# A change to a kernel

A Trainium2 kernel in raw Bass. Each change is traced through the code before it is run; then its result is given, and at the end why.

## The inputs

From the reference program:

~~~python
kernel_name = 'mk_dlrm_tower_d1_rec_r8_cd48e0'
~~~

The reference program's inputs, by name, type and shape:

~~~text
r_dense_features: float32 [512, 128]
ids: int32 [512, 26]
tbl_0: float32 [12500, 128]
tbl_1: float32 [125000, 128]
tbl_2: float32 [1250, 128]
tbl_3: float32 [1000, 128]
tbl_4: float32 [1250, 128]
tbl_5: float32 [12500, 128]
tbl_6: float32 [1000, 128]
tbl_7: float32 [1000, 128]
tbl_8: float32 [12500, 128]
tbl_9: float32 [1250, 128]
tbl_10: float32 [1250, 128]
tbl_11: float32 [12500, 128]
tbl_12: float32 [1250, 128]
tbl_13: float32 [1000, 128]
tbl_14: float32 [1000, 128]
tbl_15: float32 [1000, 128]
tbl_16: float32 [1250, 128]
tbl_17: float32 [1000, 128]
tbl_18: float32 [12500, 128]
tbl_19: float32 [12500, 128]
tbl_20: float32 [1250, 128]
tbl_21: float32 [12500, 128]
tbl_22: float32 [1250, 128]
tbl_23: float32 [12500, 128]
tbl_24: float32 [1000, 128]
tbl_25: float32 [1250, 128]
W_top1: float32 [607, 512]
b_top1: float32 [512]
W_top2: float32 [512, 256]
b_top2: float32 [256]
W_top3: float32 [256, 1]
~~~

## The kernel

This version passes the check below.

~~~python
from contextlib import ExitStack
import concourse.bass as bass
import numpy as np
from concourse import mybir
ALU = mybir.AluOpType
ACT = mybir.ActivationFunctionType
F32 = mybir.dt.float32
BF16 = mybir.dt.bfloat16
F16 = mybir.dt.float16
I32 = mybir.dt.int32
U32 = mybir.dt.uint32
P = 128
D = 128
BATCH = 512
TILES = BATCH // P
N_TABLES = 26
HOT_TABLES = [3, 6, 7, 13, 14, 15, 17, 24]
N_HOT = len(HOT_TABLES)
GATHERED = [t for t in range(N_TABLES) if t not in HOT_TABLES]
N_GATHERED = len(GATHERED)
TABLE_ROWS = {table: rows for rows, named in (
    (12500, [0, 5, 8, 11, 18, 19, 21, 23]), (125000, [1]), (1250, [2, 4, 9, 10, 12, 16, 20, 22, 25])) for table in named}
FIRST_ROW = [sum(TABLE_ROWS[t] for t in GATHERED[:n]) for n in range(N_GATHERED)]
SLOTS = N_TABLES + 1
FIRST_GATHERED = 1 + N_HOT
SLOT_FEATURE = [0] + [1 + t for t in HOT_TABLES] + [1 + t for t in GATHERED]
HOT_ROWS = 1000
HOT_CHUNKS = 8
HOT_PADDED = P * HOT_CHUNKS
HALVES = 2
HALF_CHUNKS = HOT_CHUNKS // HALVES
TABLE_RING = 3
ROWS_RING = 3
SIDE = SLOTS - 1
QUADS = 4
QUAD = 32
UNITS = 4
UNIT = P // UNITS
UNIT_GROUPS = P // (UNITS * QUADS)
BLOCKS = [(0, 0, 4), (1, 4, 9), (2, 9, 16), (3, 16, SIDE)]
CHUNKS = len(BLOCKS)
def block_rows(block):
    chunk, first, end = block
    return (end - first) * (SIDE - first)
assert max(block_rows(block) for block in BLOCKS) <= P
assert [left for _, first, end in BLOCKS for left in range(first, end)] == list(range(SIDE))
HALF = P // 2
JOBS = [(t * P, P) for t in range(TILES - 1)] + [((TILES - 1) * P, HALF), ((TILES - 1) * P + HALF, HALF)]
LAST_JOB = len(JOBS) - 1
ACT_LAST_BLOCKS = [BLOCKS[1], BLOCKS[3]]
SP_LAST_BLOCKS = [BLOCKS[0], BLOCKS[2]]
H1, H2 = 512, 256
H1_TILES, H2_TILES = H1 // P, H2 // P
FIRST_WARM_UP, NEXT_WARM_UP, LAST_WARM_UP = 5, 2, 4
RESULTS = [(0, 3), (3, 5)]
def whole_tile(t):
    return [(n, 1, t * P, P) for n in range(N_GATHERED)]
LAST_TILE = (
    [(n, 2, JOBS[3][0], HALF) for n in range(0, N_GATHERED, 2)]
    + [(0, 2, JOBS[4][0], HALF)]
    + [(n, 4, JOBS[4][0], UNIT) for n in range(2, N_GATHERED, 4)]
    + [(n, 4, JOBS[4][0] + UNIT, UNIT) for n in range(2, N_GATHERED, 4)]
)
GATHERS = [whole_tile(t) for t in range(TILES - 1)] + [LAST_TILE]
assert all(len(tile) == N_GATHERED and all(k * b == P for _, k, _, b in tile) for tile in GATHERS)
TURN_SIZES = [[4, 4, 4, 4, 2]] * (TILES - 1) + [[4, 4, 1, 1, 4, 2, 2]]
TURNS = [(t, sum(sizes[:q]), sum(sizes[:q + 1])) for t, sizes in enumerate(TURN_SIZES) for q in range(len(sizes))]
HOT_TURNS = 10
def turn_samples(at):
    t, first, end = TURNS[at]
    _, _, s, b = GATHERS[t][first]
    assert all(g[2:] == (s, b) for g in GATHERS[t][first:end])
    return s, b
def turns_before(end_sample):
    return 1 + max(at for at in range(len(TURNS)) if turn_samples(at)[0] < end_sample)
ORDER = [
    ("hot", 0), ("spread", 4), ("spread", 5), ("hot", 1), ("spread", 6), ("spread", 7), ("turn", 0), ("hot", 2),
    ("turn", 1), ("hot", 3), ("turn", 2), ("hot", 4), ("turn", 3), ("turn", 4), ("hot", 5), ("turn", 5), ("hot", 6),
    ("turn", 6), ("hot", 7), ("turn", 7),
    ("gram", 0, 0, 4), ("turn", 8), ("turn", 9), ("gram", 1, 0, 4), ("dense", 0), ("turn", 10), ("mlp1", 0),
    ("turn", 11), ("mlp2", 0), ("dense", 1), ("mlp1", 1), ("turn", 12), ("turn", 13), ("turn", 14), ("gram", 2, 0, 4),
    ("turn", 15), ("mlp2", 1), ("dense", 2), ("mlp1", 2), ("turn", 16), ("turn", 17), ("gram", 3, 0, 2),
    ("mlp2", 2), ("turn", 18), ("turn", 19), ("gram", 3, 2, 3), ("mlp3", 0), ("dense", 3), ("turn", 20), ("turn", 21),
    ("gram", 3, 3, 4), ("pairs", 4), ("mlp1", 3), ("mlp2", 3), ("dense", 4), ("warm",), ("mlp1", 4), ("mlp2", 4),
    ("mlp3", 1),
]
def dve_turns(at):
    return at >= HOT_TURNS and at % 2 == 1
def pair_row(a, b):
    a, b = min(a, b), max(a, b)
    return D + a * (SLOTS - 1) - a * (a - 1) // 2 + (b - a - 1)
def build(nc, dense_t, ids, ids_pick, row_table, hot_tables, w1_pairs, w1_dense, w2, w3, b1, b2, ident, y):
    with ExitStack() as ctx:
        def sb(name, shape, dt):
            return ctx.enter_context(nc.sbuf_tensor(name, shape, dt))
        def psum(name, shape, dt=F32):
            return ctx.enter_context(nc.psum_tensor(name, shape, dt))
        def sem(name):
            return ctx.enter_context(nc.semaphore(name))
        vec = sb("vec", [P, BATCH, QUAD], F32)
        rows = sb("rows", [P, ROWS_RING, N_GATHERED, D], F32)
        ids_sb = sb("ids_sb", [P, TILES + 1, N_GATHERED], I32)
        last_ids = sb("last_ids", [P, N_GATHERED], I32)
        hot_ids_h = sb("hot_ids_h", [N_HOT + 1, BATCH], F16)
        hot_ids_f = sb("hot_ids_f", [P, N_HOT, BATCH], F16)
        one_hot = sb("one_hot", [P, 2, HOT_CHUNKS, BATCH], BF16)
        table = sb("table", [P, TABLE_RING, HOT_CHUNKS * D], F32)
        rest1 = sb("rest1", [P, 2, HOT_CHUNKS * D], F32)
        rest2 = sb("rest2", [P, 2, HOT_CHUNKS * D], BF16)
        gram_sb = sb("gram_sb", [SIDE, 2, SIDE, P], F32)
        pair = sb("pair", [P, 2, CHUNKS, P], F32)
        warm = sb("warm", [P, BATCH], BF16)
        dense_sb = sb("dense_sb", [P, BATCH], F32)
        w1p = sb("w1p", [P, CHUNKS, H1], F32)
        w1d = sb("w1d", [P, 2, H1], F32)
        w1s = w1d[:, 0, :]
        w2_sb = sb("w2_sb", [P, H1_TILES, H2], F32)
        small = sb("small", [P, H2_TILES + H1_TILES + H2_TILES], F32)
        w3_sb = small[:, 0:H2_TILES]
        b1_sb = small[:, H2_TILES:H2_TILES + H1_TILES]
        b2_sb = small[:, H2_TILES + H1_TILES:]
        ident_sb = sb("ident_sb", [P, P], F32)
        h1_sb = sb("h1_sb", [P, 2, H1_TILES, P], F32)
        h2_sb = sb("h2_sb", [P, H2_TILES, BATCH], F32)
        ids_pick_sb = h1_sb[0:N_HOT + 1, :, :, :].rearrange("p t m b -> p (t m b)").bitcast(I32)
        hot_ids_sb = ids_pick_sb[:, 0:BATCH]
        pick_sb = ids_pick_sb[:, BATCH:].bitcast(F16).rearrange("p (i m) -> p i m", m=P)
        y_sb = sb("y_sb", [1, BATCH], F32)
        turn_ps = psum("turn_ps", [P, 2, 512])
        hot_ps = psum("hot_ps", [P, 2, BATCH])
        gram_ps = psum("gram_ps", [P, 2, 512])
        h1_ps = psum("h1_ps", [P, 2, 512])
        ids_in = sem("ids_in")
        ids_pick_in = sem("ids_pick_in")
        hot_ids_half = sem("hot_ids_half")
        ids_spread = sem("ids_spread")
        table_in = [sem(f"table_in{i}") for i in range(N_HOT)]
        ident_in = sem("ident_in")
        dense_in = sem("dense_in")
        w1d_in = sem("w1d_in")
        w1p_in = sem("w1p_in")
        pairs_in = [{block: sem(f"pairs_in{j}_{block[0]}") for block in BLOCKS} for j in range(len(JOBS))]
        mlp_in = sem("mlp_in")
        rows_in = [sem(f"rows_in{at}") for at in range(len(TURNS))]
        last_ids_set = sem("last_ids_set")
        warm_set = sem("warm_set")
        dense_set = sem("dense_set")
        pad_set = sem("pad_set")
        w1_summed = sem("w1_summed")
        ids_cast = sem("ids_cast")
        hot_ready = sem("hot_ready")
        rest1_ready = sem("rest1_ready")
        rest2_ready = sem("rest2_ready")
        hot_done = sem("hot_done")
        hot_out = sem("hot_out")
        turn_done = sem("turn_done")
        act_turned = sem("act_turned")
        dve_turned = sem("dve_turned")
        gram_done = sem("gram_done")
        act_pairs = sem("act_pairs")
        dve_pairs = sem("dve_pairs")
        h1_low_done = sem("h1_low_done")
        h1_high_done = sem("h1_high_done")
        act_h1 = sem("act_h1")
        dve_h1 = sem("dve_h1")
        h2_low_done = sem("h2_low_done")
        h2_high_done = sem("h2_high_done")
        act_h2 = sem("act_h2")
        dve_h2 = sem("dve_h2")
        mlp3_done = sem("mlp3_done")
        y_set = sem("y_set")
        y_stored = sem("y_stored")
        def h1_tile(j, m):
            at = (m % 2) * P
            return h1_ps[:, m // 2, at:at + JOBS[j][1]]
        def spread_ids(i):
            return [gram_ps, h1_ps, turn_ps, gram_ps][i // 2][:, i % 2, :]
        def h1_kept(j, m):
            return h1_sb[:, j % 2, m, 0:JOBS[j][1]]
        def h2_tile(j, m):
            return hot_ps[:, m, 0:JOBS[j][1]]
        def h2_kept(j, m):
            first, n = JOBS[j]
            return h2_sb[:, m, first:first + n]
        def result_samples(p):
            return JOBS[RESULTS[p][0]][0], sum(JOBS[RESULTS[p][1] - 1])
        def y_row(p):
            first, end = result_samples(p)
            return hot_ps[0:1, 0, P:P + end - first]
        def gram_slot(t, u):
            return (t * UNITS + u) % 2
        def turned(engine, n, of=None):
            if of is None or not dve_turns(of):
                engine.wait_ge(act_turned, sum(not dve_turns(i) for i in range(n)))
            if of is None or dve_turns(of):
                if any(dve_turns(i) for i in range(n)):
                    engine.wait_ge(dve_turned, sum(dve_turns(i) for i in range(n)))
        def turn_copy(copy, at):
            t, first, end = TURNS[at]
            s, b = turn_samples(at)
            slot = FIRST_GATHERED + GATHERS[t][first][0]
            n = (end - first) * P // b
            return copy(vec[:, s:s + b, slot:slot + n],
                        turn_ps[:, at % 2, 0:n * b].rearrange("d (n b) -> d b n", b=b))
        def pairs_moved(engine, j, chunk):
            engine.wait_ge(pairs_in[j][BLOCKS[chunk]], 16)
        def pair_rows(j, c):
            first, n = JOBS[j]
            return pair[0:block_rows(BLOCKS[c]), first // P % 2, c, first % P:first % P + n]
        def move_pairs(engine, j, blocks):
            first, n = JOBS[j]
            t = first // P
            engine.wait_ge(act_pairs, (first + n) // UNIT)
            engine.wait_ge(dve_pairs, (first + n) // UNIT)
            if t >= 2:
                engine.wait_ge(h1_high_done, t - 1)
            for block in blocks:
                c, left, left_end = block
                engine.dma_start(pair_rows(j, c), gram_sb[left:left_end, t % 2, left:SIDE, first % P:first % P + n]
                                 ).then_inc(pairs_in[j][block], 16)
        def gram_first(t, u, half):
            return t * P + u * UNIT + half * (UNIT // 2)
        def gram_copy(copy, t, u, j):
            half, second = j // 2, j % 2
            src = gram_ps[QUAD * j:QUAD * j + SIDE, gram_slot(t, u), 0:UNIT_GROUPS * 2 * SIDE]
            src = src.rearrange("f (g r) -> f r g", r=2 * SIDE)[:, second * SIDE:(second + 1) * SIDE, :]
            at = gram_first(0, u, half)
            return copy(gram_sb[0:SIDE, t % 2, :, at:at + 2 * UNIT_GROUPS].rearrange(
                "f r (g b) -> f r g b", b=2)[:, :, :, second], src)
        def high_half(x):
            return x.bitcast(BF16).rearrange("p (n h) -> p n h", h=2)[:, :, 1]
        block = ctx.enter_context(nc.Block())
        @block.sync
        def _(sp):
            sp.dma_start(ids_sb[:, :, :], ids).then_inc(ids_in, 16)
            for i in range(N_HOT):
                if i >= TABLE_RING:
                    sp.wait_ge(hot_done, i - TABLE_RING + 1)
                    sp.wait_ge(rest1_ready, HALVES * (i - TABLE_RING + 1))
                sp.dma_start(table[:, i % TABLE_RING, :], hot_tables[i].rearrange("(p c) d -> p (c d)", c=HOT_CHUNKS)
                             ).then_inc(table_in[i], 16)
                if i == 1:
                    sp.dma_start(ident_sb[:, :], ident).then_inc(ident_in, 16)
                if i == 2:
                    sp.dma_start(dense_sb[:, :], dense_t).then_inc(dense_in, 16)
                    sp.dma_start(w1d[:, :, :], w1_dense).then_inc(w1d_in, 16)
                if i == 3:
                    sp.dma_start(w1p[:, :, :], w1_pairs).then_inc(w1p_in, 16)
                    sp.dma_start(w2_sb[:, :, :], w2.rearrange("(c p) m -> p c m", p=P)).then_inc(mlp_in, 16)
                if i == 4:
                    sp.dma_start(small[:, 0:H2_TILES], w3).then_inc(mlp_in, 16)
                    sp.dma_start(small[:, H2_TILES:H2_TILES + H1_TILES], b1).then_inc(mlp_in, 16)
                    sp.dma_start(small[:, H2_TILES + H1_TILES:], b2).then_inc(mlp_in, 16)
            for j in range(LAST_JOB):
                move_pairs(sp, j, BLOCKS)
            move_pairs(sp, LAST_JOB, SP_LAST_BLOCKS)
            sp.wait_ge(y_set, len(RESULTS))
            sp.dma_start(y, y_sb[:, :]).then_inc(y_stored, 16)
            sp.wait_ge(y_stored, 16)
        @block.gpsimd
        def _(pool):
            pool.wait_ge(ids_in, 16)
            for at, (t, first, end) in enumerate(TURNS):
                if t >= ROWS_RING:
                    pool.wait_ge(turn_done, sum(turn[0] <= t - ROWS_RING for turn in TURNS))
                for n in range(first, end):
                    if t < TILES - 1:
                        pool.indirect_dma_start(
                            rows[:, t % ROWS_RING, n, :], None, row_table,
                            bass.IndirectOffsetOnAxis(ids_sb[:, t, n:n + 1].bitcast(U32), 0),
                            element_offset=FIRST_ROW[GATHERS[t][n][0]] * D,
                        ).then_inc(rows_in[at], 16)
                    else:
                        if n == 0:
                            pool.wait_ge(last_ids_set, 1)
                        pool.indirect_dma_start(
                            rows[:, t % ROWS_RING, n, :], None, row_table,
                            bass.IndirectOffsetOnAxis(last_ids[:, n:n + 1].bitcast(U32), 0),
                        ).then_inc(rows_in[at], 16)
        @block.tensor
        def _(pe):
            def hot(i):
                pe.wait_ge(table_in[i], 16)
                if i >= 2:
                    pe.wait_ge(hot_out, i - 1)
                parts = [high_half(table[:, i % TABLE_RING, :]), high_half(rest1[:, i % 2, :]), rest2[:, i % 2, :]]
                ready = [None, rest1_ready, rest2_ready]
                for n in range(3):
                    high = parts[n].rearrange("p (c d) -> p c d", d=D)
                    for c in range(HOT_CHUNKS):
                        if n == 0:
                            pe.wait_ge(hot_ready, i * HOT_CHUNKS + c + 1)
                        elif c % HALF_CHUNKS == 0:
                            pe.wait_ge(ready[n], HALVES * i + c // HALF_CHUNKS + 1)
                        mm = pe.matmul(hot_ps[:, i % 2, :], high[:, c, :], one_hot[:, i % 2, c, :],
                                       start=(n == 0 and c == 0), stop=(n == 2 and c == HOT_CHUNKS - 1))
                    if i == 0 and n == 0:
                        spread(2)
                        spread(3)
                mm.then_inc(hot_done, 1)
            def turn(at):
                t, first, end = TURNS[at]
                if at == 0:
                    pe.wait_ge(ident_in, 16)
                    pe.wait_ge(ids_cast, N_HOT)
                pe.wait_ge(rows_in[at], 16 * (end - first))
                if at >= 2:
                    turned(pe, at - 1, at - 2)
                for n in range(first, end):
                    mm = pe.transpose(turn_ps[:, at % 2, (n - first) * P:(n - first + 1) * P], rows[:, t % ROWS_RING, n, :],
                                      ident_sb[:, :])
                mm.then_inc(turn_done, 1)
            def grams_read(n):
                pe.wait_ge(act_pairs, n)
                pe.wait_ge(dve_pairs, n)
            def gram(t, first, end):
                turned(pe, turns_before(t * P + end * UNIT))
                if t == 0:
                    pe.wait_ge(hot_out, N_HOT)
                    pe.wait_ge(dense_set, 1)
                    pe.wait_ge(pad_set, 1)
                for u in range(first, end):
                    if t * UNITS + u >= 2:
                        grams_read(t * UNITS + u - 1)
                    for g in range(UNIT_GROUPS):
                        for half in range(2):
                            at = gram_first(t, u, half) + 2 * g
                            mm = pe.matmul(gram_ps[2 * QUAD * half:2 * QUAD * (half + 1), gram_slot(t, u),
                                                   g * 2 * SIDE:(g + 1) * 2 * SIDE],
                                           vec[:, at:at + 2, :].rearrange("d b s -> d (b s)"),
                                           vec[:, at:at + 2, 1:SLOTS], start=True, stop=True)
                    mm.then_inc(gram_done, 1)
            def dense(j):
                first, n = JOBS[j]
                if j == 0:
                    pe.wait_ge(w1_summed, 1)
                else:
                    pe.wait_ge(act_h1, j)
                    pe.wait_ge(dve_h1, j)
                for m in range(H1_TILES):
                    pe.matmul(h1_tile(j, m), w1s[:, m * P:(m + 1) * P], dense_sb[:, first:first + n],
                              start=(m % 2 == 0), stop=False, skip_group_check=True)
            def mlp1(j):
                if j == 0:
                    pe.wait_ge(w1p_in, 16)
                def add(m, c):
                    used = block_rows(BLOCKS[c])
                    return pe.matmul(h1_tile(j, m), w1p[0:used, c, m * P:(m + 1) * P], pair_rows(j, c),
                                     start=False, stop=(c == CHUNKS - 1), skip_group_check=True)
                alone = CHUNKS - 1 if j == LAST_JOB else 0
                for c in range(alone):
                    pairs_moved(pe, j, c)
                    for m in range(H1_TILES):
                        add(m, c)
                for c in range(alone, CHUNKS):
                    pairs_moved(pe, j, c)
                for m in range(H1_TILES):
                    for c in range(alone, CHUNKS):
                        mm = add(m, c)
                    if m == 1:
                        mm.then_inc(h1_low_done, 1)
                mm.then_inc(h1_high_done, 1)
            def mlp2(j):
                if j == 0:
                    pe.wait_ge(mlp_in, 64)
                else:
                    pe.wait_ge(act_h2, j)
                    pe.wait_ge(dve_h2, j)
                    if j == RESULTS[1][0]:
                        pe.wait_ge(y_set, 1)
                def add(m, c):
                    return pe.matmul(h2_tile(j, m), w2_sb[:, c, m * P:(m + 1) * P],
                                     h1_kept(j, c), start=(c == 0), stop=(c == H1_TILES - 1))
                pe.wait_ge(act_h1, j + 1)
                for c in (0, 1):
                    add(0, c)
                    add(1, c)
                pe.wait_ge(dve_h1, j + 1)
                add(0, 2)
                add(0, 3).then_inc(h2_low_done, 1)
                add(1, 2)
                add(1, 3).then_inc(h2_high_done, 1)
            def mlp3(p):
                first, end = result_samples(p)
                def add(c):
                    return pe.matmul(y_row(p), w3_sb[:, c:c + 1], h2_sb[:, c, first:end],
                                     start=(c == 0), stop=(c == H2_TILES - 1))
                pe.wait_ge(act_h2, RESULTS[p][1])
                add(0)
                pe.wait_ge(dve_h2, RESULTS[p][1])
                add(1).then_inc(mlp3_done, 1)
            def spread(i):
                if i >= 6:
                    pe.wait_ge(ids_cast, i - 5)
                pe.matmul(spread_ids(i), pick_sb[:, i, :], hot_ids_h[:, :], start=True, stop=True
                          ).then_inc(ids_spread, 1)
            def warm_up(n, bank):
                for _ in range(n):
                    pe.matmul(bank, warm[:, 0:P], warm[:, :], start=True, stop=True)
            def keep_warm():
                warm_up(LAST_WARM_UP, turn_ps[:, 0, :])
            def pairs(j):
                pass
            pe.wait_ge(warm_set, 1)
            warm_up(FIRST_WARM_UP, hot_ps[:, 1, :])
            pe.wait_ge(hot_ids_half, 1)
            spread(0)
            spread(1)
            warm_up(NEXT_WARM_UP, hot_ps[:, 1, :])
            steps = {"hot": hot, "spread": spread, "turn": turn, "gram": gram, "pairs": pairs,
                     "dense": dense, "mlp1": mlp1, "mlp2": mlp2, "mlp3": mlp3,
                     "warm": keep_warm}
            for name, *args in ORDER:
                steps[name](*args)
        @block.scalar
        def _(act):
            act.dma_start(ids_pick_sb, ids_pick).then_inc(ids_pick_in, 16)
            def spread(i):
                act.wait_ge(ids_spread, i + 1)
                act.copy(hot_ids_f[:, i, :], spread_ids(i)).then_inc(ids_cast, 1)
            act.wait_ge(warm_set, 1)
            act.activation(y_sb[0:1, 0:1], warm[0:1, 0:1], ACT.Identity)
            for i in range(4):
                spread(i)
            for n in range(SLOTS, QUAD):
                last_pad = act.copy(vec[:, :, n], warm[:, :])
            last_pad.then_inc(pad_set, 1)
            def hot(i):
                act.wait_ge(hot_done, i + 1)
                act.copy(vec[:, :, 1 + i], hot_ps[:, i % 2, :]).then_inc(hot_out, 1)
            def turn(at):
                if not dve_turns(at):
                    act.wait_ge(turn_done, at + 1)
                    turn_copy(act.copy, at).then_inc(act_turned, 1)
            def gram(t, first, end):
                for u in range(first, end):
                    act.wait_ge(gram_done, t * UNITS + u + 1)
                    if t >= 2 and u == 0:
                        for c in range(CHUNKS):
                            pairs_moved(act, t - 2, c)
                    for j in (0, 1):
                        last = gram_copy(act.copy, t, u, j)
                    last.then_inc(act_pairs, 1)
            def pairs(j):
                move_pairs(act, j, ACT_LAST_BLOCKS)
            def keep_warm():
                pass
            def mlp1(j):
                act.wait_ge(h1_low_done, j + 1)
                if j == 0:
                    act.wait_ge(mlp_in, 64)
                if j >= 2:
                    act.wait_ge(h2_high_done, j - 1)
                for m in (0, 1):
                    last = act.activation(h1_kept(j, m), h1_tile(j, m), ACT.Relu, bias=b1_sb[:, m:m + 1])
                last.then_inc(act_h1, 1)
            def dense(j):
                pass
            def mlp2(j):
                act.wait_ge(h2_low_done, j + 1)
                act.activation(h2_kept(j, 0), h2_tile(j, 0), ACT.Relu, bias=b2_sb[:, 0:1]).then_inc(act_h2, 1)
            def mlp3(p):
                act.wait_ge(mlp3_done, p + 1)
                first, end = result_samples(p)
                act.copy(y_sb[:, first:end], y_row(p)).then_inc(y_set, 1)
            steps = {"hot": hot, "spread": spread, "turn": turn, "gram": gram, "pairs": pairs,
                     "dense": dense, "mlp1": mlp1, "mlp2": mlp2, "mlp3": mlp3,
                     "warm": keep_warm}
            for name, *args in ORDER:
                steps[name](*args)
        @block.vector
        def _(dve):
            def prepare_hot(i):
                dve.wait_ge(ids_cast, i + 1)
                if i >= 2:
                    dve.wait_ge(hot_done, i - 1)
                for c in range(HOT_CHUNKS):
                    dve.tensor_scalar(one_hot[:, i % 2, c, :], hot_ids_f[:, i, :], float(c), None,
                                      ALU.is_equal).then_inc(hot_ready, 1)
                dve.wait_ge(table_in[i], 16)
                for h in range(HALVES):
                    part = slice(h * HALF_CHUNKS * D, (h + 1) * HALF_CHUNKS * D)
                    whole = table[:, i % TABLE_RING, part]
                    dve.tensor_tensor(rest1[:, i % 2, part], whole, high_half(whole), ALU.subtract
                                      ).then_inc(rest1_ready, 1)
                for h in range(HALVES):
                    part = slice(h * HALF_CHUNKS * D, (h + 1) * HALF_CHUNKS * D)
                    dve.wait_ge(rest1_ready, HALVES * i + h + 1)
                    whole = rest1[:, i % 2, part]
                    dve.tensor_tensor(rest2[:, i % 2, part], whole, high_half(whole), ALU.subtract
                                      ).then_inc(rest2_ready, 1)
            def hot(i):
                if i + 2 < N_HOT:
                    prepare_hot(i + 2)
                if i == 1:
                    dve.wait_ge(dense_in, 16)
                    dve.tensor_copy(vec[:, :, 0], dense_sb[:, :]).then_inc(dense_set, 1)
                    dve.wait_ge(w1d_in, 16)
                    dve.tensor_tensor(w1s[:, :], w1d[:, 0, :], w1d[:, 1, :], ALU.add).then_inc(w1_summed, 1)
                    dve.wait_ge(ids_in, 16)
                    dve.tensor_tensor(last_ids[:, :], ids_sb[:, TILES - 1, :], ids_sb[:, TILES, :], ALU.add
                                      ).then_inc(last_ids_set, 1)
            def turn(at):
                if dve_turns(at):
                    dve.wait_ge(turn_done, at + 1)
                    turn_copy(dve.tensor_copy, at).then_inc(dve_turned, 1)
            def gram(t, first, end):
                for u in range(first, end):
                    dve.wait_ge(gram_done, t * UNITS + u + 1)
                    if t >= 2 and u == 0:
                        for c in range(CHUNKS):
                            pairs_moved(dve, t - 2, c)
                    for j in (2, 3):
                        last = gram_copy(dve.tensor_copy, t, u, j)
                    last.then_inc(dve_pairs, 1)
            def pairs(j):
                pass
            def spread(i):
                pass
            def keep_warm():
                pass
            def mlp1(j):
                dve.wait_ge(h1_high_done, j + 1)
                if j == 0:
                    dve.wait_ge(mlp_in, 64)
                if j >= 2:
                    dve.wait_ge(h2_high_done, j - 1)
                for m in (2, 3):
                    last = dve.tensor_scalar(h1_kept(j, m), h1_tile(j, m), b1_sb[:, m:m + 1], 0.0, ALU.add, ALU.max)
                last.then_inc(dve_h1, 1)
            def dense(j):
                pass
            def mlp2(j):
                dve.wait_ge(h2_high_done, j + 1)
                dve.tensor_scalar(h2_kept(j, 1), h2_tile(j, 1), b2_sb[:, 1:2], 0.0, ALU.add, ALU.max
                                  ).then_inc(dve_h2, 1)
            def mlp3(p):
                pass
            dve.memset(warm[:, :], 0.0).then_inc(warm_set, 1)
            dve.wait_ge(ids_pick_in, 16)
            dve.tensor_copy(hot_ids_h[:, :], hot_ids_sb).then_inc(hot_ids_half, 1)
            prepare_hot(0)
            prepare_hot(1)
            steps = {"hot": hot, "spread": spread, "turn": turn, "gram": gram, "pairs": pairs,
                     "dense": dense, "mlp1": mlp1, "mlp2": mlp2, "mlp3": mlp3,
                     "warm": keep_warm}
            for name, *args in ORDER:
                steps[name](*args)
def kernel(**inputs):
    import concourse.bacc as bacc
    from concourse.bass_utils import run_bass_kernel_spmd
    a = {k: np.asarray(v) for k, v in inputs.items()}
    w1 = a["W_top1"]
    w1_pairs = np.zeros((P, CHUNKS, H1), np.float32)
    for c, first, end in BLOCKS:
        for left in range(first, end):
            for right in range(left, SIDE):
                w1_pairs[(left - first) * (SIDE - first) + right - first, c] = w1[
                    pair_row(SLOT_FEATURE[left], SLOT_FEATURE[right + 1])]
    hot_ids = np.concatenate([a["ids"][:, HOT_TABLES].T, np.ones((1, BATCH), np.int32)]).astype(np.int32)
    pick = np.zeros((N_HOT + 1, N_HOT, P), np.float16)
    pick[range(N_HOT), range(N_HOT)] = 1
    pick[N_HOT] = -HOT_CHUNKS * np.arange(P)
    ids = np.zeros((P, TILES + 1, N_GATHERED), np.int32)
    for t in range(TILES):
        for n, (table, k, s, b) in enumerate(GATHERS[t]):
            ids[:, t, n] = a["ids"][s:s + b, GATHERED[table:table + k]].T.reshape(P)
    for n, (table, k, _, b) in enumerate(LAST_TILE):
        ids[:, TILES, n] = np.repeat(FIRST_ROW[table:table + k], b)
    arrays = {
        "dense_t": a["r_dense_features"].T,
        "ids": ids,
        "ids_pick": np.concatenate([hot_ids, pick.reshape(N_HOT + 1, -1).view(np.int32)], axis=1),
        "w1_pairs": w1_pairs,
        "w1_dense": np.stack([w1[0:D], w1[-D:]], axis=1),
        "w2": a["W_top2"],
        "w3": a["W_top3"].reshape(H2_TILES, P).T,
        "b1": a["b_top1"].reshape(H1_TILES, P).T,
        "b2": a["b_top2"].reshape(H2_TILES, P).T,
        "ident": np.eye(P, dtype=np.float32),
    }
    arrays["row_table"] = np.concatenate([a[f"tbl_{t}"] for t in GATHERED])
    for t in HOT_TABLES:
        arrays[f"tbl_{t}"] = np.zeros((HOT_PADDED, D), np.float32)
        arrays[f"tbl_{t}"][:HOT_ROWS] = a[f"tbl_{t}"]
    arrays = {k: np.ascontiguousarray(v) for k, v in arrays.items()}
    nc = bacc.Bacc("TRN2", target_bir_lowering=False, num_devices=1)
    aps = {k: nc.dram_tensor(k, v.shape, mybir.dt.from_np(v.dtype), kind="ExternalInput").ap()
           for k, v in arrays.items()}
    y = nc.dram_tensor("y", (BATCH, 1), F32, kind="ExternalOutput").ap()
    build(nc, aps["dense_t"], aps["ids"], aps["ids_pick"], aps["row_table"],
          [aps[f"tbl_{t}"] for t in HOT_TABLES], aps["w1_pairs"], aps["w1_dense"], aps["w2"], aps["w3"],
          aps["b1"], aps["b2"], aps["ident"], y.rearrange("b o -> o b"))
    r = run_bass_kernel_spmd(nc, [arrays], core_ids=[0])
    return r.results[0]["y"]
~~~

## The check

Each version is built for the chip and then run in the instruction-level simulator with its race detector on. The run must end, and the outputs must be finite and agree with the reference within bounds. A version can fail by a data race, a semaphore race, a deadlock, NaN or inf, wrong values, a read of memory that it has not written, or a refusal by the build. The simulator fills memory that was never written with NaN and refuses most reads of bytes that still belong to an earlier tile.

## Change 1, to the kernel above

~~~diff
--- before.py
+++ after.py
@@ -37,29 +37,31 @@
 UNITS = 4
 UNIT = P // UNITS
 UNIT_GROUPS = P // (UNITS * QUADS)
-BLOCKS = [(0, 0, 4), (1, 4, 9), (2, 9, 16), (3, 16, SIDE)]
+BLOCKS = [(0, 0, 16, 18, SIDE), (1, 0, 16, 10, 18), (2, 0, 10, 0, 10), (3, 16, SIDE, 16, SIDE)]
 CHUNKS = len(BLOCKS)
 def block_rows(block):
-    chunk, first, end = block
-    return (end - first) * (SIDE - first)
+    _, left, left_end, right, right_end = block
+    return (left_end - left) * (right_end - right)
 assert max(block_rows(block) for block in BLOCKS) <= P
-assert [left for _, first, end in BLOCKS for left in range(first, end)] == list(range(SIDE))
+assert all(sum(left <= i < left_end and right <= j < right_end for _, left, left_end, right, right_end in BLOCKS) == 1
+           for i in range(SIDE) for j in range(i, SIDE))
 HALF = P // 2
-JOBS = [(t * P, P) for t in range(TILES - 1)] + [((TILES - 1) * P, HALF), ((TILES - 1) * P + HALF, HALF)]
+JOBS = [(t * P, P) for t in range(TILES)]
 LAST_JOB = len(JOBS) - 1
-ACT_LAST_BLOCKS = [BLOCKS[1], BLOCKS[3]]
-SP_LAST_BLOCKS = [BLOCKS[0], BLOCKS[2]]
+SP_BLOCKS = [BLOCKS] * 2 + [[BLOCKS[0], BLOCKS[2]]] * 2
+ACT_BLOCKS = [[]] * 2 + [[BLOCKS[1], BLOCKS[3]]] * 2
 H1, H2 = 512, 256
 H1_TILES, H2_TILES = H1 // P, H2 // P
-FIRST_WARM_UP, NEXT_WARM_UP, LAST_WARM_UP = 5, 2, 4
-RESULTS = [(0, 3), (3, 5)]
+FIRST_WARM_UP = 5
+FIRST_SPREADS = 2
+RESULTS = [(0, 3), (3, 4)]
 def whole_tile(t):
     return [(n, 1, t * P, P) for n in range(N_GATHERED)]
 LAST_TILE = (
-    [(n, 2, JOBS[3][0], HALF) for n in range(0, N_GATHERED, 2)]
-    + [(0, 2, JOBS[4][0], HALF)]
-    + [(n, 4, JOBS[4][0], UNIT) for n in range(2, N_GATHERED, 4)]
-    + [(n, 4, JOBS[4][0] + UNIT, UNIT) for n in range(2, N_GATHERED, 4)]
+    [(n, 2, (TILES - 1) * P, HALF) for n in range(0, N_GATHERED, 2)]
+    + [(0, 2, (TILES - 1) * P + HALF, HALF)]
+    + [(n, 4, BATCH - 2 * UNIT, UNIT) for n in range(2, N_GATHERED, 4)]
+    + [(n, 4, BATCH - UNIT, UNIT) for n in range(2, N_GATHERED, 4)]
 )
 GATHERS = [whole_tile(t) for t in range(TILES - 1)] + [LAST_TILE]
 assert all(len(tile) == N_GATHERED and all(k * b == P for _, k, _, b in tile) for tile in GATHERS)
@@ -73,17 +75,21 @@
     return s, b
 def turns_before(end_sample):
     return 1 + max(at for at in range(len(TURNS)) if turn_samples(at)[0] < end_sample)
+WHOLE, LOW, HIGH = (0, BATCH), (0, BATCH // 2), (BATCH // 2, BATCH)
+HOT_STEPS = [(i, WHOLE) for i in range(N_HOT - 2)] + [(N_HOT - 2, LOW), (N_HOT - 1, LOW), (N_HOT - 2, HIGH), (N_HOT - 1, HIGH)]
+LOW_STEPS = 1 + max(k for k, (_, part) in enumerate(HOT_STEPS) if part != HIGH)
 ORDER = [
-    ("hot", 0), ("spread", 4), ("spread", 5), ("hot", 1), ("spread", 6), ("spread", 7), ("turn", 0), ("hot", 2),
-    ("turn", 1), ("hot", 3), ("turn", 2), ("hot", 4), ("turn", 3), ("turn", 4), ("hot", 5), ("turn", 5), ("hot", 6),
-    ("turn", 6), ("hot", 7), ("turn", 7),
-    ("gram", 0, 0, 4), ("turn", 8), ("turn", 9), ("gram", 1, 0, 4), ("dense", 0), ("turn", 10), ("mlp1", 0),
-    ("turn", 11), ("mlp2", 0), ("dense", 1), ("mlp1", 1), ("turn", 12), ("turn", 13), ("turn", 14), ("gram", 2, 0, 4),
-    ("turn", 15), ("mlp2", 1), ("dense", 2), ("mlp1", 2), ("turn", 16), ("turn", 17), ("gram", 3, 0, 2),
-    ("mlp2", 2), ("turn", 18), ("turn", 19), ("gram", 3, 2, 3), ("mlp3", 0), ("dense", 3), ("turn", 20), ("turn", 21),
-    ("gram", 3, 3, 4), ("pairs", 4), ("mlp1", 3), ("mlp2", 3), ("dense", 4), ("warm",), ("mlp1", 4), ("mlp2", 4),
-    ("mlp3", 1),
+    ("hot", 0), ("spread", 6), ("spread", 7), ("hot", 1), ("pad", 27), ("turn", 0), ("hot", 2), ("pad", 28), ("turn", 1),
+    ("hot", 3), ("pad", 29), ("turn", 2), ("hot", 4), ("pad", 30), ("turn", 3), ("hot", 5), ("pad", 31), ("turn", 4),
+    ("hot", 6), ("turn", 5), ("hot", 7), ("turn", 6), ("turn", 7), ("gram", 0, 0, 4), ("turn", 8), ("turn", 9),
+    ("dense", 0), ("gram", 1, 0, 4), ("mlp1", 0), ("turn", 10), ("hot", 8), ("dense", 1), ("mlp2", 0), ("turn", 11),
+    ("mlp1", 1), ("hot", 9), ("turn", 12), ("turn", 13), ("mlp2", 1), ("turn", 14), ("gram", 2, 0, 4), ("pairs", 2),
+    ("turn", 15), ("turn", 16), ("turn", 17), ("dense", 2), ("gram", 3, 0, 2), ("mlp1", 2), ("turn", 18), ("turn", 19),
+    ("mlp2", 2), ("gram", 3, 2, 3), ("turn", 20), ("turn", 21), ("dense", 3), ("gram", 3, 3, 4), ("pairs", 3),
+    ("mlp3", 0), ("warm", 10), ("mlp1", 3), ("mlp2", 3), ("mlp3", 1),
 ]
+def steps_before(step, kind):
+    return sum(other[0] == kind for other in ORDER[:ORDER.index(step)])
 def dve_turns(at):
     return at >= HOT_TURNS and at % 2 == 1
 def pair_row(a, b):
@@ -101,7 +107,8 @@
         rows = sb("rows", [P, ROWS_RING, N_GATHERED, D], F32)
         ids_sb = sb("ids_sb", [P, TILES + 1, N_GATHERED], I32)
         last_ids = sb("last_ids", [P, N_GATHERED], I32)
-        hot_ids_h = sb("hot_ids_h", [N_HOT + 1, BATCH], F16)
+        hot_ids_h = sb("hot_ids_h", [P, BATCH], F16)
+        pick_h = sb("pick_h", [P, N_HOT, P], F16)
         hot_ids_f = sb("hot_ids_f", [P, N_HOT, BATCH], F16)
         one_hot = sb("one_hot", [P, 2, HOT_CHUNKS, BATCH], BF16)
         table = sb("table", [P, TABLE_RING, HOT_CHUNKS * D], F32)
@@ -132,7 +139,9 @@
         h1_ps = psum("h1_ps", [P, 2, 512])
         ids_in = sem("ids_in")
         ids_pick_in = sem("ids_pick_in")
+        spread_cleared = sem("spread_cleared")
         hot_ids_half = sem("hot_ids_half")
+        picks_set = sem("picks_set")
         ids_spread = sem("ids_spread")
         table_in = [sem(f"table_in{i}") for i in range(N_HOT)]
         ident_in = sem("ident_in")
@@ -173,6 +182,9 @@
         def h1_tile(j, m):
             at = (m % 2) * P
             return h1_ps[:, m // 2, at:at + JOBS[j][1]]
+        def hot_part(k):
+            i, (first, end) = HOT_STEPS[k]
+            return hot_ps[:, k % 2, 0:end - first]
         def spread_ids(i):
             return [gram_ps, h1_ps, turn_ps, gram_ps][i // 2][:, i % 2, :]
         def h1_kept(j, m):
@@ -205,18 +217,15 @@
         def pairs_moved(engine, j, chunk):
             engine.wait_ge(pairs_in[j][BLOCKS[chunk]], 16)
         def pair_rows(j, c):
-            first, n = JOBS[j]
-            return pair[0:block_rows(BLOCKS[c]), first // P % 2, c, first % P:first % P + n]
+            return pair[0:block_rows(BLOCKS[c]), j % 2, c, :]
         def move_pairs(engine, j, blocks):
-            first, n = JOBS[j]
-            t = first // P
-            engine.wait_ge(act_pairs, (first + n) // UNIT)
-            engine.wait_ge(dve_pairs, (first + n) // UNIT)
-            if t >= 2:
-                engine.wait_ge(h1_high_done, t - 1)
+            engine.wait_ge(act_pairs, UNITS * (j + 1))
+            engine.wait_ge(dve_pairs, UNITS * (j + 1))
+            if j >= 2:
+                engine.wait_ge(h1_high_done, j - 1)
             for block in blocks:
-                c, left, left_end = block
-                engine.dma_start(pair_rows(j, c), gram_sb[left:left_end, t % 2, left:SIDE, first % P:first % P + n]
+                c, left, left_end, right, right_end = block
+                engine.dma_start(pair_rows(j, c), gram_sb[left:left_end, j % 2, right:right_end, :]
                                  ).then_inc(pairs_in[j][block], 16)
         def gram_first(t, u, half):
             return t * P + u * UNIT + half * (UNIT // 2)
@@ -251,9 +260,8 @@
                     sp.dma_start(small[:, 0:H2_TILES], w3).then_inc(mlp_in, 16)
                     sp.dma_start(small[:, H2_TILES:H2_TILES + H1_TILES], b1).then_inc(mlp_in, 16)
                     sp.dma_start(small[:, H2_TILES + H1_TILES:], b2).then_inc(mlp_in, 16)
-            for j in range(LAST_JOB):
-                move_pairs(sp, j, BLOCKS)
-            move_pairs(sp, LAST_JOB, SP_LAST_BLOCKS)
+            for j in range(len(JOBS)):
+                move_pairs(sp, j, SP_BLOCKS[j])
             sp.wait_ge(y_set, len(RESULTS))
             sp.dma_start(y, y_sb[:, :]).then_inc(y_stored, 16)
             sp.wait_ge(y_stored, 16)
@@ -279,10 +287,14 @@
                         ).then_inc(rows_in[at], 16)
         @block.tensor
         def _(pe):
-            def hot(i):
+            def hot(k):
+                i, (first, end) = HOT_STEPS[k]
                 pe.wait_ge(table_in[i], 16)
-                if i >= 2:
-                    pe.wait_ge(hot_out, i - 1)
+                if k >= 2:
+                    pe.wait_ge(hot_out, k - 1)
+                if steps_before(("hot", k), "mlp2"):
+                    pe.wait_ge(act_h2, steps_before(("hot", k), "mlp2"))
+                    pe.wait_ge(dve_h2, steps_before(("hot", k), "mlp2"))
                 parts = [high_half(table[:, i % TABLE_RING, :]), high_half(rest1[:, i % 2, :]), rest2[:, i % 2, :]]
                 ready = [None, rest1_ready, rest2_ready]
                 for n in range(3):
@@ -292,11 +304,11 @@
                             pe.wait_ge(hot_ready, i * HOT_CHUNKS + c + 1)
                         elif c % HALF_CHUNKS == 0:
                             pe.wait_ge(ready[n], HALVES * i + c // HALF_CHUNKS + 1)
-                        mm = pe.matmul(hot_ps[:, i % 2, :], high[:, c, :], one_hot[:, i % 2, c, :],
+                        mm = pe.matmul(hot_part(k), high[:, c, :], one_hot[:, i % 2, c, first:end],
                                        start=(n == 0 and c == 0), stop=(n == 2 and c == HOT_CHUNKS - 1))
-                    if i == 0 and n == 0:
-                        spread(2)
-                        spread(3)
+                    if k == 0 and n == 0:
+                        for spread_next in range(FIRST_SPREADS, 6):
+                            spread(spread_next)
                 mm.then_inc(hot_done, 1)
             def turn(at):
                 t, first, end = TURNS[at]
@@ -316,9 +328,11 @@
             def gram(t, first, end):
                 turned(pe, turns_before(t * P + end * UNIT))
                 if t == 0:
-                    pe.wait_ge(hot_out, N_HOT)
+                    pe.wait_ge(hot_out, LOW_STEPS)
                     pe.wait_ge(dense_set, 1)
-                    pe.wait_ge(pad_set, 1)
+                    pe.wait_ge(pad_set, QUAD - SLOTS)
+                if t == BATCH // 2 // P:
+                    pe.wait_ge(hot_out, len(HOT_STEPS))
                 for u in range(first, end):
                     if t * UNITS + u >= 2:
                         grams_read(t * UNITS + u - 1)
@@ -335,8 +349,8 @@
                 if j == 0:
                     pe.wait_ge(w1_summed, 1)
                 else:
-                    pe.wait_ge(act_h1, j)
-                    pe.wait_ge(dve_h1, j)
+                    pe.wait_ge(act_h1, 2 * j)
+                    pe.wait_ge(dve_h1, 2 * j)
                 for m in range(H1_TILES):
                     pe.matmul(h1_tile(j, m), w1s[:, m * P:(m + 1) * P], dense_sb[:, first:first + n],
                               start=(m % 2 == 0), stop=False, skip_group_check=True)
@@ -347,18 +361,12 @@
                     used = block_rows(BLOCKS[c])
                     return pe.matmul(h1_tile(j, m), w1p[0:used, c, m * P:(m + 1) * P], pair_rows(j, c),
                                      start=False, stop=(c == CHUNKS - 1), skip_group_check=True)
-                alone = CHUNKS - 1 if j == LAST_JOB else 0
-                for c in range(alone):
+                for c in range(CHUNKS):
                     pairs_moved(pe, j, c)
                     for m in range(H1_TILES):
-                        add(m, c)
-                for c in range(alone, CHUNKS):
-                    pairs_moved(pe, j, c)
-                for m in range(H1_TILES):
-                    for c in range(alone, CHUNKS):
                         mm = add(m, c)
-                    if m == 1:
-                        mm.then_inc(h1_low_done, 1)
+                        if m == 1 and c == CHUNKS - 1:
+                            mm.then_inc(h1_low_done, 1)
                 mm.then_inc(h1_high_done, 1)
             def mlp2(j):
                 if j == 0:
@@ -368,15 +376,17 @@
                     pe.wait_ge(dve_h2, j)
                     if j == RESULTS[1][0]:
                         pe.wait_ge(y_set, 1)
+                pe.wait_ge(hot_out, steps_before(("mlp2", j), "hot"))
                 def add(m, c):
                     return pe.matmul(h2_tile(j, m), w2_sb[:, c, m * P:(m + 1) * P],
                                      h1_kept(j, c), start=(c == 0), stop=(c == H1_TILES - 1))
-                pe.wait_ge(act_h1, j + 1)
                 for c in (0, 1):
+                    pe.wait_ge(act_h1, 2 * j + c + 1)
                     add(0, c)
                     add(1, c)
-                pe.wait_ge(dve_h1, j + 1)
+                pe.wait_ge(dve_h1, 2 * j + 1)
                 add(0, 2)
+                pe.wait_ge(dve_h1, 2 * j + 2)
                 add(0, 3).then_inc(h2_low_done, 1)
                 add(1, 2)
                 add(1, 3).then_inc(h2_high_done, 1)
@@ -390,26 +400,28 @@
                 pe.wait_ge(dve_h2, RESULTS[p][1])
                 add(1).then_inc(mlp3_done, 1)
             def spread(i):
+                pe.wait_ge(picks_set, 1 if i < FIRST_SPREADS else 2)
                 if i >= 6:
                     pe.wait_ge(ids_cast, i - 5)
-                pe.matmul(spread_ids(i), pick_sb[:, i, :], hot_ids_h[:, :], start=True, stop=True
+                pe.matmul(spread_ids(i), pick_h[:, i, :], hot_ids_h[:, :], start=True, stop=True
                           ).then_inc(ids_spread, 1)
             def warm_up(n, bank):
                 for _ in range(n):
                     pe.matmul(bank, warm[:, 0:P], warm[:, :], start=True, stop=True)
-            def keep_warm():
-                warm_up(LAST_WARM_UP, turn_ps[:, 0, :])
+            def keep_warm(n):
+                warm_up(n, turn_ps[:, 0, :])
+            def pad(n):
+                pass
             def pairs(j):
                 pass
             pe.wait_ge(warm_set, 1)
             warm_up(FIRST_WARM_UP, hot_ps[:, 1, :])
             pe.wait_ge(hot_ids_half, 1)
-            spread(0)
-            spread(1)
-            warm_up(NEXT_WARM_UP, hot_ps[:, 1, :])
+            for i in range(FIRST_SPREADS):
+                spread(i)
             steps = {"hot": hot, "spread": spread, "turn": turn, "gram": gram, "pairs": pairs,
                      "dense": dense, "mlp1": mlp1, "mlp2": mlp2, "mlp3": mlp3,
-                     "warm": keep_warm}
+                     "warm": keep_warm, "pad": pad}
             for name, *args in ORDER:
                 steps[name](*args)
         @block.scalar
@@ -420,14 +432,18 @@
                 act.copy(hot_ids_f[:, i, :], spread_ids(i)).then_inc(ids_cast, 1)
             act.wait_ge(warm_set, 1)
             act.activation(y_sb[0:1, 0:1], warm[0:1, 0:1], ACT.Identity)
-            for i in range(4):
+            act.wait_ge(ids_pick_in, 16)
+            act.wait_ge(spread_cleared, 1)
+            for first, end in ((0, FIRST_SPREADS), (FIRST_SPREADS, N_HOT)):
+                act.copy(pick_h[0:N_HOT + 1, first:end, :], pick_sb[:, first:end, :]).then_inc(picks_set, 1)
+            for i in range(6):
                 spread(i)
-            for n in range(SLOTS, QUAD):
-                last_pad = act.copy(vec[:, :, n], warm[:, :])
-            last_pad.then_inc(pad_set, 1)
-            def hot(i):
-                act.wait_ge(hot_done, i + 1)
-                act.copy(vec[:, :, 1 + i], hot_ps[:, i % 2, :]).then_inc(hot_out, 1)
+            def pad(n):
+                act.copy(vec[:, :, n], warm[:, :]).then_inc(pad_set, 1)
+            def hot(k):
+                i, (first, end) = HOT_STEPS[k]
+                act.wait_ge(hot_done, k + 1)
+                act.copy(vec[:, first:end, 1 + i], hot_part(k)).then_inc(hot_out, 1)
             def turn(at):
                 if not dve_turns(at):
                     act.wait_ge(turn_done, at + 1)
@@ -442,8 +458,8 @@
                         last = gram_copy(act.copy, t, u, j)
                     last.then_inc(act_pairs, 1)
             def pairs(j):
-                move_pairs(act, j, ACT_LAST_BLOCKS)
-            def keep_warm():
+                move_pairs(act, j, ACT_BLOCKS[j])
+            def keep_warm(n):
                 pass
             def mlp1(j):
                 act.wait_ge(h1_low_done, j + 1)
@@ -452,8 +468,7 @@
                 if j >= 2:
                     act.wait_ge(h2_high_done, j - 1)
                 for m in (0, 1):
-                    last = act.activation(h1_kept(j, m), h1_tile(j, m), ACT.Relu, bias=b1_sb[:, m:m + 1])
-                last.then_inc(act_h1, 1)
+                    act.activation(h1_kept(j, m), h1_tile(j, m), ACT.Relu, bias=b1_sb[:, m:m + 1]).then_inc(act_h1, 1)
             def dense(j):
                 pass
             def mlp2(j):
@@ -465,7 +480,7 @@
                 act.copy(y_sb[:, first:end], y_row(p)).then_inc(y_set, 1)
             steps = {"hot": hot, "spread": spread, "turn": turn, "gram": gram, "pairs": pairs,
                      "dense": dense, "mlp1": mlp1, "mlp2": mlp2, "mlp3": mlp3,
-                     "warm": keep_warm}
+                     "warm": keep_warm, "pad": pad}
             for name, *args in ORDER:
                 steps[name](*args)
         @block.vector
@@ -515,9 +530,11 @@
                     last.then_inc(dve_pairs, 1)
             def pairs(j):
                 pass
+            def pad(n):
+                pass
             def spread(i):
                 pass
-            def keep_warm():
+            def keep_warm(n):
                 pass
             def mlp1(j):
                 dve.wait_ge(h1_high_done, j + 1)
@@ -526,8 +543,8 @@
                 if j >= 2:
                     dve.wait_ge(h2_high_done, j - 1)
                 for m in (2, 3):
-                    last = dve.tensor_scalar(h1_kept(j, m), h1_tile(j, m), b1_sb[:, m:m + 1], 0.0, ALU.add, ALU.max)
-                last.then_inc(dve_h1, 1)
+                    dve.tensor_scalar(h1_kept(j, m), h1_tile(j, m), b1_sb[:, m:m + 1], 0.0, ALU.add, ALU.max
+                                      ).then_inc(dve_h1, 1)
             def dense(j):
                 pass
             def mlp2(j):
@@ -537,13 +554,15 @@
             def mlp3(p):
                 pass
             dve.memset(warm[:, :], 0.0).then_inc(warm_set, 1)
+            dve.memset(hot_ids_h[:, :], 0.0)
+            dve.memset(pick_h[:, :, :], 0.0).then_inc(spread_cleared, 1)
             dve.wait_ge(ids_pick_in, 16)
-            dve.tensor_copy(hot_ids_h[:, :], hot_ids_sb).then_inc(hot_ids_half, 1)
+            dve.tensor_copy(hot_ids_h[0:N_HOT + 1, :], hot_ids_sb).then_inc(hot_ids_half, 1)
             prepare_hot(0)
             prepare_hot(1)
             steps = {"hot": hot, "spread": spread, "turn": turn, "gram": gram, "pairs": pairs,
                      "dense": dense, "mlp1": mlp1, "mlp2": mlp2, "mlp3": mlp3,
-                     "warm": keep_warm}
+                     "warm": keep_warm, "pad": pad}
             for name, *args in ORDER:
                 steps[name](*args)
 def kernel(**inputs):
@@ -552,10 +571,10 @@
     a = {k: np.asarray(v) for k, v in inputs.items()}
     w1 = a["W_top1"]
     w1_pairs = np.zeros((P, CHUNKS, H1), np.float32)
-    for c, first, end in BLOCKS:
-        for left in range(first, end):
-            for right in range(left, SIDE):
-                w1_pairs[(left - first) * (SIDE - first) + right - first, c] = w1[
+    for c, left_first, left_end, right_first, right_end in BLOCKS:
+        for left in range(left_first, left_end):
+            for right in range(max(left, right_first), right_end):
+                w1_pairs[(left - left_first) * (right_end - right_first) + right - right_first, c] = w1[
                     pair_row(SLOT_FEATURE[left], SLOT_FEATURE[right + 1])]
     hot_ids = np.concatenate([a["ids"][:, HOT_TABLES].T, np.ones((1, BATCH), np.int32)]).astype(np.int32)
     pick = np.zeros((N_HOT + 1, N_HOT, P), np.float16)
~~~

### Trace

1. The diff in order.
   - BLOCKS become rectangles (left range × right range).
   - JOBS becomes four jobs of 128.
   - SP/ACT block lists are per job; RESULTS becomes (0,3),(3,4).
   - LAST_TILE offsets are rewritten.
   - HOT_STEPS has ten steps; ORDER is new, with "pad", hot 8 and hot 9.
   - hot_ids_h grows to 128 partitions; pick_h is new, with semaphores spread_cleared and picks_set.
   - hot_part picks a bank of hot_ps by k.
   - pair_rows and move_pairs are indexed by j.
   - PE hot, gram, mlp2 and spread get new waits, and dense's counts double.
   - ACT gets pick copies, six early spreads and separate pads.
   - act_h1 and dve_h1 now rise by two per job.
   - DVE gets two memsets; the host w1_pairs loop changes.

2. Blocks. The row counts are 16·8=128, 16·8=128, 10·10=100 and 10·10=100. Is each (i≤j) covered once? For i<16, j≥18 is block 0 and j in 10..17 is block 1; j<10 forces i<10, block 2. For i≥16, j≥16 is block 3. The assert holds. Blocks 1 to 3 also carry entries with left>right. gram_sb rows 0:26 by all 26 columns are written by the gram copies, so these are finite, and `np.zeros` leaves their weights at zero. The host row `(left - left_first) * (right_end - right_first) + right - right_first` matches the DMA's row-major order for [16,8,128] into 128 rows.

3. Last tile. 384, 448, 448 and 480 are the same starts as before. Turns 15-17 hold the nine gathers at 384, turns 18 and 19 those at 448, turns 20 and 21 those at 480. gram(3,0,2) needs 18 turns and follows turn 17. gram(3,2,3) needs 20 and follows turn 19. gram(3,3,4) needs 22 and follows turn 21. gram 0, 1 and 2 need 5, 10 and 15 turns, all earlier in ORDER.

4. Startup. DVE clears warm, hot_ids_h and pick_h, then increments spread_cleared. ACT waits for ids_pick_in and spread_cleared before `act.copy(pick_h[0:N_HOT + 1, first:end, :]`. PE waits for picks_set 1 for spreads 0-1 and 2 for 2-7. All 128 rows of both operands are defined: rows 9 and up are zeros, rows 0-8 are copied. Sizes and fp16 dtypes agree; start partition 0 is legal.

5. Is the hot_ids_h memset ordered with `dve.tensor_copy(hot_ids_h[0:N_HOT + 1, :]`? Both are DVE writes; between them stand the larger pick_h memset and the wait on ids_pick_in, which does not name the memset. The Trainium skill's PSUM page calls the VectorE queue strict FIFO, and its Vector page warns about stale same-engine reads. Here nothing is read, only overwritten. In-order pipelined writes land in order, with a 1024-element memset between. PE reads after hot_ids_half, incremented by the last of the three. This is a small remaining risk with a detector that demands a semaphore for write after write.

6. Spread banks. 0,1 use gram_ps; 2,3 h1_ps; 4,5 turn_ps; 6,7 gram_ps again. Spreads 6 and 7 wait for ids_cast 1 and 2, the casts of 0 and 1. turn(0) waits for ids_cast 8, so banks of spreads 4 and 5 are drained before transposes, and later h1 and gram writes follow it on PE. ACT casts 0-5 first and PE issues 2-5 inside hot 0 after its first eight matmuls; those need table_in[0] and hot_ready from prepare_hot(0), which needs ids_cast 1. No cycle. pick_sb lies in h1_sb slot 1; its later writers come after picks_set through PE matmuls.

7. Hot steps. k=0..5 are whole tables, k=6 (6,LOW), k=7 (7,LOW), k=8 (6,HIGH), k=9 (7,HIGH). Could table 6 or 7 be overwritten before 8 and 9? Table 7 loads slot 1 after hot_done 5, when table 4 is finished; nothing loads afterwards. one_hot and rest slots 0 and 1 keep 6 and 7, since DVE `if i + 2 < N_HOT` stops at k=5. LOW_STEPS is 8.

8. Does gram see the hot vectors? gram(0) waits for hot_out 8, giving samples 0..255 for slots 7 and 8. gram(1) also stays below 256. gram(2) waits for hot_out 10. ACT writes for k=8 touch only samples 256:512, disjoint from gram 0 and 1. Pads 27..31 each increment pad_set; gram waits for 5.

9. hot_ps is shared with h2 and y.
   - hot(8) in bank 0 waits for hot_out 7, which drains k=6; no mlp2 precedes it.
   - mlp2(0) waits for hot_out 9, covering k=7 and 8.
   - hot(9) in bank 1 waits for act_h2 1, dve_h2 1 and hot_out 8.
   - mlp2(1) waits for hot_out 10, act_h2 1 and dve_h2 1.
   - mlp3(0) writes bank 0, columns 128..511, after act_h2 3.
   - mlp2(3) waits for y_set 1 before its start matmul in that bank.
   - mlp3(1) writes columns 128..255 after act_h2 4.
   
   The PSUM page's bank × quadrant rule is kept in each case.

10. h1 path. dense(1) waits for act_h1 2 and dve_h1 2, dense(3) for 6 and 6; both engines add two per job. In mlp1 at c=3, `if m == 1 and c == CHUNKS - 1` raises h1_low_done once; PE then writes only bank 1 while ACT reads bank 0. mlp2(j) reads c=0,1 after act_h1 2j+1, 2j+2 and c=2,3 after the dve_h1 equivalents, since each increment sits on its own tile. Accumulation: dense m=0 and 2 start their banks, m=1 and 3 find cleared bits and overwrite. Slot reuse at job 2 waits for h2_high_done 1, at job 3 for 2.

11. Pair moves. For j=0,1 SP moves all four; for j=2,3 SP moves blocks 0,2 and ACT 1,3, so each semaphore gets 16 once. pair slot j%2 is reused after h1_high_done j-1. gram_sb slot reuse by gram(2) and gram(3) waits on pairs_in[0] and [1] on both engines. ACT's pairs(2) waits for act_pairs 12, dve_pairs 12 and h1_high_done 1; gram 2 and mlp1(0) are earlier in ORDER. pairs(3) needs 16, 16 and 2, likewise earlier. PE, ACT and DVE follow one ORDER, and no circular wait appears.

12. Warm-up of ten matmuls writes turn_ps bank 0. gram(3,3,4) already waited for every turn copy, and turn 20 was its last user. The pad, pairs and warm entries exist with matching arguments on PE, ACT and DVE.

13. Space. Growth is 2048 B for pick_h. Sum: vec 65536, rows 27648, ids 432, hot_ids_h 1024, pick_h 2048, hot_ids_f 8192, one_hot 16384, table 12288, rest1 and rest2 12288, gram_sb 26624, pair 4096, warm 1024, dense 2048, w1p and w1d 12288, w2 4096, small 32, ident 512, h1 and h2 8192, y 2048: 206800 B against about 212992. It fits. Semaphores fall, with four pairs_in fewer and two new ones.

14. Weighing. No failure was found. The riskiest new access is hot(9) reusing hot_ps bank 1 between mlp2(0) and mlp2(1), closed by `pe.wait_ge(dve_h2, steps_before(("hot", k), "mlp2"))` and mlp2's hot_out wait. The remaining doubt is the DVE write after write of step 5. The forecast is a pass.

Verdict before the run: it passes the check (chance of passing: 82 in 100).

### Result

The version failed with a data race.

~~~text
RaceCondition: Single-core race (core 0)
WRITE(hot_ids_h) without proper synchronization with prior op WRITE(hot_ids_h) which is DVE instruction #2, but this WRITE is only synchronized with DVE instructions through #0.
Prior Instruction I-1512 : DVE Memset out=[dt.uint32@hot_ids_h_set:[[256, 128], [1, 256]]] mode=Const constant=0 
Current Instruction I-1515 : DVE TensorCopy wait:S[ids_pick_in]>=16 out=[dt.float16@hot_ids_h_set:[[512, 9], [1, 512]]] in=[dt.int32@h1_sb_set:[[1024, 9], [1, 512]]]  update:S[hot_ids_half]++1
~~~

## Trying a fix

Step 5 names this pair of DVE writes. The prior write #2 is the full `hot_ids_h` memset; the current I-1515 is the nine-row copy, whose `ids_pick_in` wait leaves DVE covered only through #0. DVE must wait for `spread_cleared`, raised by the later `pick_h` memset.

~~~diff
--- before.py
+++ after.py
@@ -557,4 +557,5 @@
             dve.memset(hot_ids_h[:, :], 0.0)
             dve.memset(pick_h[:, :, :], 0.0).then_inc(spread_cleared, 1)
+            dve.wait_ge(spread_cleared, 1)
             dve.wait_ge(ids_pick_in, 16)
             dve.tensor_copy(hot_ids_h[0:N_HOT + 1, :], hot_ids_sb).then_inc(hot_ids_half, 1)
~~~

The `pick_h` memset follows the `hot_ids_h` memset on the in-order DVE, so its increment covers both before the copy is issued. The count reaches exactly 1 and depends on no other engine, so no cycle or space is added. ACT already waits for the same count before writing `pick_h`. The remaining risk is a later fault hidden by this early stop, most likely in the shared `hot_ps` banks, though their waits trace clean. Chance of passing: 88 in 100.

The patched version passed the check.

The run confirms that one DVE wait on the `pick_h` memset's increment orders the earlier `hot_ids_h` memset before the copy, and the check finds no second fault. It does not show chip behavior, as the patched version was not run on a chip. The fault is cured; given up is any overlap of the copy with the `pick_h` memset, whose bytes it does not touch. ACT's wait for 1 stays right.

## Why change 1 failed

In this check, two DVE writes to the same bytes need a wait that covers the first one's completion, or an explicit drain, between them; program order is not enough. Before the change the copy was the only writer of `hot_ids_h`. On a chip, the Trainium skill's VectorE page reports stale same-engine reads that one intervening DVE op removed, and `pick_h`'s memset intervenes here; those are measurements of reads after writes, so harm to this write after write looks unlikely but is not settled.

The trace in hindsight. Step 5 reached the exact pair and closed it with "In-order pipelined writes land in order", an order that the checker does not grant to two overlapping DVE writes with no wait or explicit drain between them. It treated strict FIFO issue as completion, and reasoned that only reads can go stale. The same kernel waits for DVE's own `rest1_ready` before DVE reads `rest1`, so same-engine edges are written out there. Step 5's remark that PE reads after `hot_ids_half`, incremented by the last of the three, is not the fault. Waiting for the increment of a later instruction on one engine is what the passing kernel does too, as in `last.then_inc(dve_pairs, 1)` after two copies, and the patched version relies on it for the first memset, which still increments nothing. What was missing is a wait by DVE itself before it overwrites. Step 14 carried the doubt forward, but wrongly called `hot(9)`'s reuse of bank 1 the riskiest new access and forecast a pass. A recount of the space total, 206800 B, holds.

To carry over. When a change adds a second write to the same bytes on one DVE queue, such as a clearing memset before a partial overwrite, look for an explicit drain between them, or for a wait between them on the increment of the first write or of a later DVE compute instruction, or on a count that is reached only after such an increment has been waited for; a wait on an unrelated load does not order the pair for this checker. If a repair adds another increment to a semaphore, recount every existing wait on it.
